# Pre-norm attention layers and mixture-of-experts feed-forward blocks in one kernel

A Trainium2 kernel in raw Bass, and a series of changes to it. Each change is traced through the code, then its result is given.

The kernel keeps the residual stream in `x_sb` as 32 tiles of 128 rows and runs a prologue, attention layers (`project`, `attend`, `finish_attention`) and expert layers (`route`, `experts`) over it. In `attend`, each of 16 steps handles four heads: TensorE forms scores from operands split into bf16 parts, ScalarE exponentiates them into the two-slot buffer `Ex`, and TensorE sums the value products in two PSUM banks. VectorE meanwhile takes the row maxima of the following step, and GpSimd masks the diagonal tiles of the causal kind. All ordering is by hand: every `Signal` wraps one semaphore, waits ask for `base + n`, and `close` moves `base` on by a phase's increments so that the next phase can reuse the semaphore.

## The inputs

The reference program's inputs, by name, type and shape:

~~~text
L0_attn_a_x: float32 [4, 1024, 128]
L0_attn_a_w_qkv: float32 [128, 384]
L0_attn_a_w_out: float32 [128, 128]
L0_attn_a_b_out: float32 [128]
L0_attn_b_Wq: float32 [128, 128]
L0_attn_b_bq: float32 [128]
L0_attn_b_Wk: float32 [128, 128]
L0_attn_b_bk: float32 [128]
L0_attn_b_Wv: float32 [128, 128]
L0_attn_b_bv: float32 [128]
L0_attn_b_Wo: float32 [128, 128]
L0_attn_b_bo: float32 [128]
L0_attn_b_decay_params: float32 [16, 2]
L0_attn_b_mix_weights: float32 [16, 2]
L0_ffn_router_w: float32 [128, 8]
L0_ffn_w_in: float32 [8, 128, 128]
L0_ffn_b_in: float32 [8, 128]
L0_ffn_w_out: float32 [8, 128, 128]
L0_ffn_b_out: float32 [8, 128]
L1_attn_a_Wqkv: float32 [384, 128]
L1_attn_a_bqkv: float32 [384]
L1_attn_a_Wgate: float32 [128, 128]
L1_attn_a_bgate: float32 [128]
L1_attn_a_Wout: float32 [128, 128]
L1_attn_a_bout: float32 [128]
L1_attn_a_pos_bias: float32 [68, 16]
L1_attn_a_offsets: int32 [68]
L1_attn_b_qw: float32 [128, 128]
L1_attn_b_kw: float32 [128, 128]
L1_attn_b_vw: float32 [128, 128]
L1_attn_b_ow: float32 [128, 128]
L1_ffn_router_w: float32 [128, 8]
L1_ffn_w1: float32 [8, 128, 128]
L1_ffn_w2: float32 [8, 128, 128]
L1_ffn_shared_gate_up: float32 [128, 256]
L1_ffn_shared_down: float32 [128, 128]
L1_ffn_shared_gate_w: float32 [128, 1]
~~~

## The kernel

This version passes the check below. Parts that the changes do not touch are left out, as marked.

~~~python
import concourse.bass as bass
from concourse import mybir
from contextlib import ExitStack
fp32 = mybir.dt.float32
bf16 = mybir.dt.bfloat16
i32 = mybir.dt.int32
ALU = mybir.AluOpType
ACT = mybir.ActivationFunctionType
AX = mybir.AxisListType
B, T, D = 4, 1024, 128
H, HD = 16, 8
E = 8
P = 128
TILES = B * T // P
TPB = T // P
CH = 512
TPC = CH // P
NCH = B * T // CH
G, GH = 4, 4
PARTS = 3
ROWS = PARTS * PARTS * HD
VW = HD + 1
NEG = -1.0e30
SCALE = float(HD) ** -0.5
EPS = 1e-5
LN_D = 32
NOFF = 68
TABX = 1920
ROWX = TABX + 127
class Signal:
    def __init__(self, sem):
        self.sem, self.base = sem, 1
    def __call__(self, n):
        return self.sem, self.base + n
    def close(self, total):
        self.base += total
def hybrid_program(nc, t, out):
    ctx = ExitStack()
    with ctx:
        used = {}
        def sb(name, shape, dt=fp32, where=ctx):
            used[name] = used.get(name, 0) + 1
            name += f"_{used[name]}" if used[name] > 1 else ""
            return where.enter_context(nc.sbuf_tensor(name, shape, dt))
        def dram(name, shape, dt=fp32):
            return nc.dram_tensor(name, shape, dt, kind="Internal").ap()
        signals = {}
        def sig(name):
            if name not in signals:
                signals[name] = Signal(ctx.enter_context(nc.semaphore(name)))
                nc.sync.sem_inc(signals[name].sem, 1)
            return signals[name]
        x_sb = sb("x_sb", [P, TILES + TPC, D])
        stats = sb("stats", [P, TILES, 6])
        meanvar = sb("meanvar", [P, TILES + TPC, 2])
        rstd = sb("rstd", [P, TILES + TPC])
        ident = sb("ident", [P, P])
        eps = sb("eps", [P, 1])
        xn = sb("xn", [P, 2, TPC, D])
        xTc = sb("xTc", [P, 2, CH])
        V_sb = sb("V_sb", [P, B, G, TPB, GH * VW])
        bank = [ctx.enter_context(nc.psum_tensor(f"bank{i}", [P, CH], fp32)) for i in range(8)]
        q3_d = dram("q3_d", [G * B, PARTS, LN_D * T], bf16)
        k3_d = dram("k3_d", [G * B, PARTS, LN_D * T], bf16)
        ol_d = dram("ol_d", [G * B * GH, VW, T])
        rl_d = dram("rl_d", [G * B * GH, T])
# ... lines 67 to 73 left out
        def at(ap, offset, dims):
            return bass.AP(ap.tensor, offset, dims)
        def prologue():
            W = T + 127
            with ExitStack() as mem:
# ... lines 79 to 111 left out
                LOADS = 10
# ... lines 113 to 132 left out
                @block.gpsimd
                def _(pool):
                    nc.gpsimd.memset(three[:], 1.0).then_inc(three_set.sem, 1)
                    nc.gpsimd.memset(V_sb[:], 1.0).then_inc(filled.sem, 1)
                    nc.gpsimd.memset(x_sb[:, TILES:TILES + TPC, :], 0.0).then_inc(filled.sem, 1)
                    nc.gpsimd.memset(meanvar[:, TILES:TILES + TPC, :], 0.0).then_inc(filled.sem, 1)
                    nc.gpsimd.memset(rstd[:, TILES:TILES + TPC], 1.0).then_inc(filled.sem, 1)
                    nc.gpsimd.memset(eps[:], EPS).then_inc(filled.sem, 1)
                @block.vector
                def _(v):
                    done = [0]
                    def step(ins):
                        done[0] += 1
                        ins.then_inc(vstep.sem, 1)
                        v.wait_ge(*vstep(done[0]))
                    v.wait_ge(*loaded(16 * LOADS))
                    step(nc.vector.tensor_scalar(clip[:], clip[:], 0.01, 0.9999, ALU.max, ALU.min))
                    nc.vector.tensor_reduce(mix_nmax[:], mixes[:], AX.X, ALU.max, negate=True).then_inc(clipped.sem, 1)
                    nc.vector.tensor_reduce(pb_nmax[:], pbT[:], AX.X, ALU.max, negate=True).then_inc(biasmax.sem, 1)
                    step(nc.vector.tensor_copy(off_f[:], off_i[:]))
                    nc.vector.tensor_scalar(hot[:, :, :], deltas[:, :, :], off_f[:, 0:1], None,
# ... lines 154 to 165 left out
                    for r in range(2):
                        for c, (a, b) in enumerate(cuts):
# ... lines 168 to 171 left out
                            step(nc.vector.tensor_scalar(esum[:, r, a:b], bank[k][64:64 + H, 0:b - a],
                                                         1e-18, None, ALU.max))
                    nc.vector.tensor_scalar(flag[:], count[:], 1.5, None, ALU.is_gt).then_inc(esum_ready.sem, 1)
                    v.wait_ge(*lse_done(1))
                    step(nc.vector.tensor_scalar(lse[:], lse[:], pb_nmax[:, 0:1], None, ALU.subtract))
# ... lines 177 to 182 left out
                def _(act):
                    act.wait_ge(*clipped(1))
                    nc.scalar.activation(lndp[:], clip[:], ACT.Ln).then_inc(logs.sem, 1)
                    nc.scalar.activation(mix_exp[:], mixes[:], ACT.Exp, bias=mix_nmax[:, 0:1]).then_inc(mixexp.sem, 1)
                    act.wait_ge(*biasmax(1))
                    nc.scalar.activation(pexp[:], pbT[:], ACT.Exp, bias=pb_nmax[:, 0:1]).then_inc(pbexp.sem, 1)
                    act.wait_ge(*logs(1))
                    for n in range(2):
                        nc.scalar.activation(power[:, n, :], dist[:], ACT.Exp, scale=lndp[:, n:n + 1]).then_inc(powers.sem, 1)
                    act.wait_ge(*esum_ready(1))
                    nc.scalar.activation(lse[:], esum[:], ACT.Ln).then_inc(lse_done.sem, 1)
                @block.tensor
                def _(pe):
                    pe.wait_ge(*loaded(16 * LOADS))
                    pe.wait_ge(*pbexp(1))
                    nc.tensor.transpose(bank[7][0:NOFF, 0:H], pexp[:], ident[0:H, 0:H]).then_inc(pexpT.sem, 1)
                    pe.wait_ge(*hot_ready(2))
                    for r in range(2):
                        for c, (a, b) in enumerate(cuts):
                            nc.tensor.matmul(bank[r * len(cuts) + c][0:96, 0:b - a], three[:], hot[:, r, a:b],
                                             start=True, stop=True).then_inc(sums.sem, 1)
        def norm_signals():
            return {n: sig("ln_" + n) for n in ("stats", "aggr", "std", "rstd", "norm", "transposed", "copied")}
        def close_norm(s):
            for n, total in (("stats", TILES // TPC), ("aggr", 1), ("std", 1), ("rstd", 1),
                             ("norm", NCH + 1), ("transposed", NCH + 1), ("copied", NCH + 1)):
                s[n].close(total)
        def vector_statistics(v, s):
            with v.Fori(0, TILES // TPC) as c:
                for k in range(TPC):
                    ins = nc.vector.bn_stats(stats[:, bass.ds(c * TPC + k, 1), :], x_sb[:, bass.ds(c * TPC + k, 1), :])
                ins.then_inc(s["stats"].sem, 1)
            v.wait_ge(*s["stats"](TILES // TPC))
            for n in range(TILES):
                ins = nc.vector.bn_aggr(meanvar[:, n, :], stats[:, n, :])
            ins.then_inc(s["aggr"].sem, 1)
            v.wait_ge(*s["std"](1))
            nc.vector.reciprocal(rstd[:, 0:TILES], rstd[:, 0:TILES]).then_inc(s["rstd"].sem, 1)
            v.wait_ge(*s["rstd"](1))
        def scalar_statistics(act, s):
            act.wait_ge(*s["aggr"](1))
            nc.scalar.activation(rstd[:, 0:TILES], meanvar[:, 0:TILES, 1], ACT.Sqrt,
                                 bias=eps[:, 0:1]).then_inc(s["std"].sem, 1)
        def vector_normalise(v, s, c, slot):
            v.wait_ge(*s["transposed"](c - 1 if not isinstance(c, int) or c > 1 else 0))
            for k in range(TPC):
                tile = c * TPC + k
                ins = nc.vector.tensor_scalar(
                    xn[:, slot, k, :], x_sb[:, tile, :] if isinstance(c, int) else x_sb[:, bass.ds(tile, 1), :],
                    meanvar[:, tile, 0:1] if isinstance(c, int) else meanvar[:, bass.ds(tile, 1), 0],
                    rstd[:, tile:tile + 1] if isinstance(c, int) else rstd[:, bass.ds(tile, 1)],
                    ALU.subtract, ALU.mult)
            ins.then_inc(s["norm"].sem, 1)
        def tensor_transpose(pe, s, c, slot):
            pe.wait_ge(*s["norm"](c + 1))
            pe.wait_ge(*s["copied"](c))
            for k in range(TPC):
                ins = nc.tensor.transpose(bank[0][:, k * P:(k + 1) * P], xn[:, slot, k, :], ident[:])
            ins.then_inc(s["transposed"].sem, 1)
        def project(cfg):
            rope, biased, gated = cfg["rope"], cfg["biased"], cfg["gated"]
            NQ = 4 if rope else 2
            with ExitStack() as mem:
# ... lines 246 to 264 left out
                def v_slot(b, half, k):
                    flat = V_sb[:, :, :, :, :].rearrange("p b g n c -> p b (g n c)")
                    tile = flat[:, bass.ds(b, 1), :].rearrange("p b (g n h d) -> p b g n h d", g=G, n=TPB, h=GH)
                    return tile[:, 0, :, half * TPC + k, :, 0:HD]
# ... lines 269 to 315 left out
                def _(act):
                    scalar_statistics(act, ln)
                    def copy_transposed(c, slot):
                        act.wait_ge(*ln["transposed"](c + 1))
                        if not isinstance(c, int):
                            act.wait_ge(*(g_made if gated else v_made)(c - 1))
                        nc.scalar.activation(xTc[:, slot, :], bank[0][:], ACT.Copy).then_inc(ln["copied"].sem, 1)
# ... lines 323 to 326 left out
                    with act.Fori(0, B) as b:
                        for half in range(2):
                            c = b * 2 + half
                            copy_transposed(c + 1, 1 - half)
                            for n in range(2):
# ... lines 332 to 344 left out
                                act.wait_ge(*stored[half](b * (16 * 2 * G)))
                                nc.scalar.activation(split[:, half, n, 0, :], full[:, n, :], ACT.Copy).then_inc(hi_ready.sem, 1)
                            if not biased:
                                act.wait_ge(*v_made(c + 1))
# ... lines 349 to 357 left out
                def _(v):
                    v.wait_ge(*loaded(16 * nloads))
                    if biased:
                        nc.vector.tensor_scalar(b_q[:], b_qk[:, 0:1], SCALE, None, ALU.mult).then_inc(scaled.sem, 1)
                    vector_statistics(v, ln)
                    vector_normalise(v, ln, 0, 0)
# ... lines 364 to 392 left out
                if rope:
                    @block.gpsimd
                    def _(pool):
                        with pool.Fori(0, B) as b:
                            for half in range(2):
                                c = b * 2 + half
                                for n in range(2):
                                    pool.wait_ge(*turned(2 * c + n + 1))
                                    pool.wait_ge(*r_ready(2 * c))
                                    nc.gpsimd.tensor_tensor(full[:, n, :], direct[:, n, :], partner[:, n, :],
                                                            ALU.add).then_inc(f_ready.sem, 1)
            close_norm(ln)
            for s, n in ((loaded, 16 * nloads), (scaled, int(biased)), (v_made, NCH), (g_made, NCH * gated),
                         (v_out, NCH), (g_out, NCH * gated), (turned, 2 * NCH * rope), (f_ready, 2 * NCH),
                         (hi_ready, 2 * NCH), (r_ready, 2 * NCH), (mid_ready, 2 * NCH), (lo_ready, 2 * NCH),
                         (stored[0], 16 * 2 * G * B), (stored[1], 16 * 2 * G * B)):
                s.close(n)
            for s in made:
                s.close(NCH)
        def attend(cfg):
            kind = cfg["kind"]
            full = kind == "decay"
            adds = kind == "sparse"
            STEPS = G * B
            units = [(I, j, 0 if full else max(0, P * j - CH * I))
                     for I in range(T // CH) for j in range(TPB if full else (CH // P) * (I + 1))]
            U = len(units)
            diagonal = [] if kind != "causal" else [u for u, (I, j, q0) in enumerate(units) if j >= (CH // P) * I]
            parts = [(h, i, m, min(CH, (T if full else P * (i + 1)) - CH * m))
                     for i in range(TPB) for h in range(GH) for m in range(T // CH) if full or P * (i + 1) > CH * m]
            NP = len(parts)
            share = [NP * u // (U - 1) for u in range(U)] + [NP]
            MW = TABX if full else T
            with ExitStack() as mem:
                QA = [sb(f"QA{i}", [ROWS + 1, GH, T], bf16, where=mem) for i in range(B)]
                KA = [sb(f"KA{i}", [ROWS + 1, GH, T], bf16, where=mem) for i in range(B)]
                Vt = [sb(f"Vt{i}", [P, TPB, GH * VW], where=mem) for i in range(B)]
                Ex = sb("Ex", [P, 2, GH, CH], where=mem)
                Ov = sb("Ov", [P, T // CH, CH], where=mem)
                mx = sb("mx", [P, GH * TPB, 2], where=mem)
                nmax = sb("nmax", [P, GH * TPB], where=mem)
                nrow = sb("nrow", [GH * TPB, P], bf16, where=mem)
                waste = sb("waste", [P, 2, CH], bf16, where=mem)
                ntab = GH if kind != "causal" else 1
                tab_f = sb("tab_f", [P, 1, MW], where=mem) if kind != "causal" else None
                tab_m = sb("tab_m", [P, ntab, MW], bf16, where=mem)
                tab_e = sb("tab_e", [P, GH, MW], where=mem) if kind != "causal" else None
                pick = sb("pick", [ROWS + 1, P], bf16, where=mem) if full else None
                ready = [sig(f"at_operands{i}") for i in range(B)]
                once = sig("at_constants")
                filled = sig("at_filled")
                tabf, tabm, tabe = sig("at_row_table"), sig("at_max_table"), sig("at_exp_table")
                m_scores, m_taken = sig("at_first_scores"), sig("at_maxima")
                m_seen, d_seen = sig("at_first_scores_seen"), sig("at_diagonal_seen")
                n_ready, n_turned, n_copied, n_stored = (sig("at_negated"), sig("at_negated_turned"),
                                                         sig("at_negated_copied"), sig("at_negated_stored"))
                scores, biased, lowered, exped, masked = (sig("at_scores"), sig("at_scores_biased"),
                                                          sig("at_scores_lowered"), sig("at_exp"), sig("at_masked"))
                summed, o_out, o_stored = sig("at_values_summed"), sig("at_output_copied"), [sig("at_output_stored0"), sig("at_output_stored1")]
                block = mem.enter_context(nc.Block())
                NLOAD = 2 + PARTS
                NONCE = B + (kind == "causal") + full
                S_BANKS, M_BANKS, O_BANKS = (0, 1, 2, 3), (4, 5), (6, 7)
                def step_of(g, b):
                    return g * B + b
                def over_steps(eng, body):
                    with eng.Fori(0, G - 1) as g:
                        for b in range(B):
                            body(g, b, False)
                    for b in range(B):
                        body(G - 1, b, b == B - 1)
                @block.sync
                def _(sp):
                    def load(g, b):
                        it = step_of(g, b)
                        base = it * (PARTS * LN_D * T)
                        sp.dma_start(QA[b][0:ROWS, :, :], at(q3_d, base, [[0, PARTS], [GH * T, PARTS * HD], [1, GH * T]])).then_inc(ready[b].sem, 16)
                        for r in range(PARTS):
                            sp.dma_start(KA[b][r * PARTS * HD:(r + 1) * PARTS * HD, :, :],
                                         at(k3_d, base + r * (LN_D * T), [[0, PARTS], [GH * T, HD], [1, GH * T]])).then_inc(ready[b].sem, 16)
                        flat = V_sb[:, b, :, :, :].rearrange("p g n c -> p g (n c)")
                        sp.dma_start(Vt[b][:, :, :].rearrange("p n c -> p (n c)"),
                                     flat[:, g, :] if isinstance(g, int) else flat[:, bass.ds(g, 1), :]).then_inc(ready[b].sem, 16)
                    if kind == "causal":
                        sp.dma_start(tab_m[:, 0, :], t["causal"]).then_inc(once.sem, 16)
                    for i in range(B):
                        sp.dma_start(KA[i][ROWS:ROWS + 1, :, :], t["ones"]).then_inc(once.sem, 16)
                    if full:
                        sp.dma_start(pick[:], t["pick"]).then_inc(once.sem, 16)
                    def load_tab_m(g):
                        for h in range(GH):
                            n = g * GH + h
                            sp.wait_ge(*tabm(n))
                            sp.dma_start(tab_f[:, 0, :], at(decay_t if full else biasr_t, n * (P * MW),
                                                            [[MW, P], [1, MW]])).then_inc(tabf.sem, 16)
                    def load_tab_e(g):
                        for h in range(GH):
                            if not isinstance(g, int) or g > 0:
                                sp.wait_ge(*biased(g * (B * U * GH)))
                            sp.dma_start(tab_e[:, h, :], at(decay_t if full else bias_t, (g * GH + h) * (P * MW),
                                                            [[MW, P], [1, MW]])).then_inc(tabe.sem, 16)
                    def store_row(b, it):
                        sp.wait_ge(*n_copied(it + 1))
                        sp.dma_start(QA[b][ROWS:ROWS + 1, :, :], nrow[:]).then_inc(n_stored.sem, 16)
# ... lines 497 to 505 left out
                    def body(g, b, last):
                        it = step_of(g, b)
                        more = not (isinstance(g, int) and g == G - 1)
                        def stores(I):
                            sp.wait_ge(*o_out(it * 2 + I + 1))
                            for h in range(GH):
                                sp.dma_start(at(ol_d, it * (GH * VW * T) + (h * VW * T + I * CH), [[T, VW], [1, CH]]),
                                             Ov[32 * h:32 * h + VW, I, :]).then_inc(o_stored[I].sem, 16)
# ... lines 514 to 524 left out
                    for I in range(2):
                        sp.wait_ge(*o_stored[I](16 * GH * STEPS))
                @block.tensor
                def _(pe):
                    def first_scores(g, b, lo, hi):
                        it = step_of(g, b)
                        for n in range(lo, hi):
                            h, i, m, width = parts[n]
                            if not (isinstance(it, int) and it == 0 and n < 2):
                                pe.wait_ge(*m_taken(it * NP + n - 1))
                            nc.tensor.matmul(bank[M_BANKS[n % 2]][:, 0:width], QA[b][0:ROWS, h, i * P:(i + 1) * P],
                                             KA[b][0:ROWS, h, m * CH:m * CH + width], start=True,
                                             stop=True).then_inc(m_scores.sem, 1)
                    def turn_maxima(it):
                        pe.wait_ge(*n_ready(it + 1))
                        nc.tensor.transpose(bank[M_BANKS[0]][0:GH * TPB, 0:P], nmax[:], ident[:]).then_inc(n_turned.sem, 1)
                    def values(g, b, u):
                        it = step_of(g, b)
                        I, j, q0 = units[u]
                        pe.wait_ge(*exped((it * U + u + 1) * GH))
                        if u in diagonal:
                            pe.wait_ge(*masked(it * len(diagonal) + diagonal.index(u) + 1))
                        first = u == 0 or units[u - 1][0] != I
                        lastu = u == U - 1 or units[u + 1][0] != I
                        if first:
                            if not (isinstance(it, int) and it == 0):
                                pe.wait_ge(*o_out(it * 2 - (1 if I == 0 and b > 0 else 0)))
                        for h in range(GH):
                            ins = nc.tensor.matmul(bank[O_BANKS[I]][32 * h:32 * h + VW, q0:CH],
                                                   Vt[b][:, j, h * VW:(h + 1) * VW], Ex[:, u % 2, h, 0:CH - q0],
                                                   start=first, stop=lastu)
                        ins.then_inc(summed.sem, 1)
                    def second_scores(g, b, u):
                        it = step_of(g, b)
                        I, j, q0 = units[u]
                        for h in range(GH):
                            n = (it * U + u) * GH + h
                            pe.wait_ge(*exped(n - GH + 1 if b > 0 or u > 0 else n - h))
                            nc.tensor.matmul(bank[S_BANKS[h]][:, 0:CH - q0],
                                             KA[b][0:ROWS + (not full), h, j * P:(j + 1) * P],
                                             QA[b][0:ROWS + (not full), h, I * CH + q0:(I + 1) * CH],
                                             start=True, stop=True).then_inc(scores.sem, 1)
                    def lower_scores(g, b, u):
                        it = step_of(g, b)
                        I, j, q0 = units[u]
                        for h in range(GH):
                            pe.wait_ge(*biased((it * U + u) * GH + h + 1))
                            nc.tensor.matmul(bank[S_BANKS[h]][:, :], pick[:], QA[b][0:ROWS + 1, h, I * CH:(I + 1) * CH],
                                             start=False, stop=True, skip_group_check=True).then_inc(lowered.sem, 1)
# ... lines 574 to 600 left out
                def _(act):
                    def copy_row(it):
                        act.wait_ge(*n_turned(it + 1))
                        if not (isinstance(it, int) and it == 0):
                            act.wait_ge(*n_stored(16 * it))
                        nc.scalar.activation(nrow[:], bank[M_BANKS[0]][0:GH * TPB, 0:P], ACT.Copy).then_inc(n_copied.sem, 1)
                    copy_row(0)
                    def copy_output(it, I):
                        act.wait_ge(*summed(it * U + [n for n, x in enumerate(units) if x[0] == I][-1] + 1))
                        if not (isinstance(it, int) and it == 0):
                            act.wait_ge(*o_stored[I](it * (16 * GH)))
                        nc.scalar.activation(Ov[:, I, :], bank[O_BANKS[I]][:], ACT.Copy).then_inc(o_out.sem, 1)
                    def body(g, b, last):
                        it = step_of(g, b)
                        for u in range(U):
                            I, j, q0 = units[u]
                            for h in range(GH):
                                n = (it * U + u) * GH + h
                                act.wait_ge(*(scores if kind == "causal" else lowered if full else biased)(n + 1))
                                if h == 0 and b + u > 0:
                                    act.wait_ge(*summed(it * U + u - 1))
                                elif h == 0:
                                    act.wait_ge(*summed(it * U))
                                nc.scalar.activation(Ex[:, u % 2, h, 0:CH - q0], bank[S_BANKS[h]][:, 0:CH - q0],
                                                     ACT.Exp).then_inc(exped.sem, 1)
                            if u > 1 and units[u - 2][0] != units[u - 1][0]:
                                copy_output(it, 0)
# ... lines 628 to 632 left out
                def _(v):
# ... lines 634 to 636 left out
                    v.wait_ge(*filled(1))
                    if kind == "causal":
                        v.wait_ge(*once(16 * NONCE))
                    def convert_tables(g):
                        for h in range(GH):
                            n = g * GH + h
                            v.wait_ge(*tabf(16 * (n + 1)))
                            nc.vector.tensor_copy(tab_m[:, h, :], tab_f[:, 0, :]).then_inc(tabm.sem, 1)
                        v.wait_ge(*tabm(g * GH + GH))
                    def maxima(it, lo, hi):
                        for n in range(lo, hi):
                            h, i, m, width = parts[n]
                            if not (isinstance(it, int) and it == 0 and n < 2):
                                v.wait_ge(*m_taken(it * NP + n - 1))
                            v.wait_ge(*m_scores(it * NP + n + 1))
                            v.sem_inc(m_seen.sem, 1)
                            c0 = CH * m + (TPB - 1 - i) * P
                            tab = tab_m[:, h if kind != "causal" else 0, c0:c0 + width]
                            nc.vector.tensor_tensor_reduce(out=waste[:, n % 2, 0:width], in0=bank[M_BANKS[n % 2]][:, 0:width],
                                                           in1=tab, scale=1.0, scalar=NEG * 1e8,
                                                           op0=ALU.mult if full else ALU.add, op1=ALU.max,
                                                           accum_out=mx[:, h * TPB + i, m:m + 1]).then_inc(m_taken.sem, 1)
                    def negate(it):
                        v.wait_ge(*m_taken((it + 1) * NP))
                        if not (isinstance(it, int) and it == 0):
                            v.wait_ge(*n_turned(it))
                        nc.vector.tensor_reduce(nmax[:], mx[:], AX.X, ALU.max, negate=True).then_inc(n_ready.sem, 1)
                    if kind != "causal":
                        convert_tables(0)
                    maxima(0, 0, NP)
                    negate(0)
                    def body(g, b, last):
# ... lines 669 to 675 left out
                        for u in range(U):
                            if kind != "causal":
                                I, j, q0 = units[u]
                                c0 = CH * I + q0 - P * j + (TABX - T if full else 0)
                                for h in range(GH):
                                    n = (it * U + u) * GH + h
                                    v.wait_ge(*scores(n + 1))
                                    s = bank[S_BANKS[h]][:, 0:CH - q0]
                                    nc.vector.tensor_tensor(s, s, tab_e[:, h, c0:c0 + CH - q0],
                                                            ALU.mult if full else ALU.add).then_inc(biased.sem, 1)
                            if not last:
                                maxima(it + 1, share[u], share[u + 1])
                                if u == U - 2:
                                    negate(it + 1)
                    over_steps(v, body)
                if diagonal:
                    @block.gpsimd
                    def _(pool):
                        def body(g, b, last):
                            it = step_of(g, b)
                            for k, u in enumerate(diagonal):
                                pool.wait_ge(*exped((it * U + u + 1) * GH))
                                pool.sem_inc(d_seen.sem, 1)
                                tile = Ex[:, u % 2, :, 0:P]
                                nc.gpsimd.affine_select(out=tile, in_=tile, compare_op=ALU.is_ge, fill=0.0, base=0,
                                                        pattern=[[0, GH], [1, P]], channel_multiplier=-1).then_inc(masked.sem, 1)
                        over_steps(pool, body)
            D8 = len(diagonal)
            other = kind != "causal"
            for s in ready:
                s.close(16 * NLOAD * G)
            for s, n in ((once, 16 * NONCE), (filled, 1), (tabf, 16 * GH * G * other),
                         (tabm, GH * G * other), (tabe, 16 * GH * G * other), (m_scores, NP * STEPS), (m_taken, NP * STEPS),
                         (n_ready, STEPS), (n_turned, STEPS), (n_copied, STEPS), (n_stored, 16 * STEPS),
                         (scores, U * GH * STEPS), (biased, U * GH * STEPS * other), (lowered, U * GH * STEPS * full),
                         (exped, U * GH * STEPS), (masked, D8 * STEPS), (m_seen, NP * STEPS), (d_seen, D8 * STEPS), (summed, U * STEPS), (o_out, 2 * STEPS),
                         (o_stored[0], 16 * GH * STEPS), (o_stored[1], 16 * GH * STEPS)):
                s.close(n)
        def finish_attention(cfg):
            gated, biased = cfg["gated"], cfg["out_biased"]
            with ExitStack() as mem:
                den = sb("den", [P, CH], where=mem)
                inv = sb("inv", [P, CH], where=mem)
                w_o = sb("w_o", [P, P], where=mem)
                b_o = sb("b_o", [P, P], where=mem)
                O = sb("O", [P, 2, T], where=mem)
                R = sb("R", [P, 2, T], where=mem)
                N = sb("N", [P, 2, T], where=mem)
                loaded, den_in = sig("fa_loaded"), sig("fa_denominators")
                inverted, inv_stored = sig("fa_inverted"), sig("fa_inverses_stored")
                o_in = [sig("fa_output0"), sig("fa_output1")]
# ... lines 727 to 729 left out
                NL = 1 + biased
# ... lines 731 to 770 left out
                if biased:
                    @block.gpsimd
                    def _(pool):
                        pool.wait_ge(*loaded(16 * NL))
                        for c in range(NCH):
                            dst = x_sb[:, c * TPC:(c + 1) * TPC, :]
                            nc.gpsimd.tensor_tensor(dst, dst, b_o[:, :].unsqueeze(1).to_broadcast([P, TPC, D]),
                                                    ALU.add).then_inc(bias_added.sem, 1)
# ... lines 779 to 796 left out
        def route(cfg, mem_xT, weight):
            shared = cfg["shared"]
            NR = E + shared
            with ExitStack() as mem:
# ... lines 801 to 815 left out
                def _(sp):
                    sp.dma_start(w_r[:], cfg["w_r"]).then_inc(loaded.sem, 16)
                    sp.dma_start(number[:], t["number"].partition_broadcast(P)).then_inc(loaded.sem, 16)
                @block.tensor
                def _(pe):
# ... lines 821 to 833 left out
                def _(act):
                    scalar_statistics(act, ln)
                    def copy_transposed(c, slot):
                        act.wait_ge(*ln["transposed"](c + 1))
                        if not isinstance(c, int):
                            act.wait_ge(*made(c - 1))
                            act.wait_ge(*xT_kept(c - 1))
                        nc.scalar.activation(xTc[:, slot, :], bank[0][:], ACT.Copy).then_inc(ln["copied"].sem, 1)
                    copy_transposed(0, 0)
                    with act.Fori(0, NCH // 2) as cc:
                        for half in range(2):
                            c = cc * 2 + half
                            copy_transposed(c + 1, 1 - half)
                            act.wait_ge(*ln["copied"](c + 1))
                            nc.scalar.activation(mem_xT[:, bass.ds(c * CH, CH)], xTc[:, half, :], ACT.Copy).then_inc(xT_kept.sem, 1)
                    act.wait_ge(*shift_ready(1))
                    nc.scalar.activation(shifted[:], shifted[:], ACT.Exp).then_inc(exp_ready.sem, 1)
# ... lines 851 to 866 left out
                    def chained(ins):
                        done[0] += 1
                        ins.then_inc(step.sem, 1)
                        v.wait_ge(*step(done[0]))
# ... lines 871 to 903 left out
        def experts(cfg, xT, weight):
            shared = cfg["shared"]
            NR = E + shared
            NE = E + shared
            act_fn = ACT.Silu if shared else ACT.Gelu_apprx_tanh
            with ExitStack() as mem:
# ... lines 910 to 922 left out
                NL = 2 if shared else 3 + TPC
                ADDS = NE * TPC + (not shared)
                H_BANKS, GATE_BANK, UP_BANK, Y_BANKS, B_BANK = (0, 1), 2, 3, (4, 5), 6
                @block.sync
                def _(sp):
                    sp.dma_start(w_up[:], cfg["w_up"].rearrange("p (e f) -> p e f", f=P)).then_inc(loaded.sem, 16)
                    sp.dma_start(w_down[:], cfg["w_down"].rearrange("p (e f) -> p e f", f=P)).then_inc(loaded.sem, 16)
                    if not shared:
                        sp.dma_start(b_up[:], cfg["b_up"]).then_inc(loaded.sem, 16)
                        sp.wait_ge(*filled(1))
                        for k in range(TPC):
                            sp.dma_start(b_down[k * E:(k + 1) * E, k * P:(k + 1) * P], cfg["b_down"]).then_inc(loaded.sem, 16)
                if not shared:
                    @block.gpsimd
                    def _(pool):
                        nc.gpsimd.memset(b_down[:], 0.0).then_inc(filled.sem, 1)
                        nc.gpsimd.memset(wst[:], 0.0).then_inc(filled.sem, 1)
                        pool.wait_ge(*filled(2))
                        with pool.Fori(0, NCH // 2) as cc:
                            for half in range(2):
                                c = cc * 2 + half
                                pool.wait_ge(*turned(cc * 2))
                                nc.gpsimd.tensor_copy(wst[:, half, 0:TPC * E].rearrange("p (n e) -> p n e", e=E),
                                                      weight[:, bass.ds(c * TPC, TPC), 0:E]).then_inc(staged.sem, 1)
# ... lines 947 to 949 left out
                    def down_products(c, half, e):
                        d = half * NE + e
                        pe.wait_ge(*(active(c * E + e + 1) if e < E else gated(c + 1)))
                        pe.wait_ge(*added_before(c, half, e))
                        for k in range(TPC):
                            ins = nc.tensor.matmul(bank[Y_BANKS[d % 2]][:, k * P:(k + 1) * P],
                                                   h[:, d % 2, k * P:(k + 1) * P], w_down[:, e, :], start=True, stop=True)
                        ins.then_inc(down.sem, 1)
                    def added_before(c, half, e):
                        if e >= 2:
                            return added(c * ADDS + (e - 1) * TPC)
                        return added(c * ADDS if half == 0 else c * ADDS - (not shared) - (1 - e) * TPC)
# ... lines 962 to 987 left out
                def _(act):
                    act.wait_ge(*loaded(16 * NL))
                    with act.Fori(0, NCH // 2) as cc:
                        for half in range(2):
                            c = cc * 2 + half
                            for e in range(E):
                                n, d = c * NE + e, half * NE + e
                                act.wait_ge(*up(c * E + e + 1))
                                act.wait_ge(*down(n - 1 if e >= 2 or half else c * NE))
                                if shared:
                                    ins = nc.scalar.activation(h[:, d % 2, :], bank[H_BANKS[e % 2]][:], act_fn)
# ... lines 999 to 1041 left out
        def epilogue():
            with ExitStack() as mem:
                stored = sig("x_stored")
                block = mem.enter_context(nc.Block())
                @block.sync
                def _(sp):
                    sp.dma_start(out.rearrange("(n p) f -> p n f", p=P), x_sb[:, 0:TILES, :]).then_inc(stored.sem, 16)
                    sp.wait_ge(*stored(16))
        gate_sb = [None]
        def attention(cfg):
            with ExitStack() as mem:
                if cfg["gated"]:
                    gate_sb[0] = sb("gate_sb", [P, B * T], where=mem)
                project(cfg)
                attend(cfg)
                finish_attention(cfg)
        def moe(cfg):
            with ExitStack() as mem:
                xT = sb("xT", [P, B * T], where=mem)
                weight = sb("weight", [P, TILES, E + 1], where=mem)
                route(cfg, xT, weight)
                experts(cfg, xT, weight)
# ... lines 1064 to 1080 left out
def kernel(**inputs):
# ... lines 1082 to 1084 left out
    def get(name):
        return np.asarray(inputs[name])
    perm = np.array([(GH * g + h) * HD + d for g in range(G) for d in range(HD) for h in range(GH)])
    swap = np.array([(GH * g + h) * HD + (d ^ 1) for g in range(G) for d in range(HD) for h in range(GH)])
    def side_by_side(*parts):
        return np.ascontiguousarray(np.concatenate(parts, axis=1))
    def column(*rows):
        return np.ascontiguousarray(np.stack(rows, axis=1))
    def experts(w):
        return np.ascontiguousarray(w.transpose(1, 0, 2).reshape(P, -1))
    f32, half_type = np.float32, mybir.dt.np(bf16)
    a = {}
    a["x"] = np.ascontiguousarray(get("L0_attn_a_x").reshape(B * T, D))
    a["ident"] = np.eye(P, dtype=f32)
    cols = np.arange(T) - (T - P)
    a["causal"] = np.where(cols[None, :] > np.arange(P)[:, None], f32(NEG), f32(0)).astype(half_type)
    a["ones"] = np.ones((1, GH * T), dtype=half_type)
    pick = np.zeros((ROWS + 1, P), dtype=f32)
    pick[ROWS] = 1
    a["pick"] = pick.astype(half_type)
    a["dist"] = np.abs(np.arange(ROWX) - (T - 1)).astype(f32)[None, :]
    a["delta"] = (np.arange(T + 127) - 127).astype(f32)[None, :]
    a["deltar"] = (T - 1 - np.arange(T + 127)).astype(f32)[None, :]
    a["number"] = (E - np.arange(E)).astype(f32)[None, :]
    inv_freq = (f32(1) / (f32(10000) ** (np.arange(0, HD, 2).astype(f32) / f32(HD)))).astype(f32)
    angle = (np.arange(T).astype(f32)[:, None] * inv_freq[None, :]).astype(f32).astype(np.float64)
    dims = np.array([d for g in range(G) for d in range(HD) for h in range(GH)])
    cos = np.cos(angle)[:, dims // 2].T
    sin = (np.sin(angle)[:, dims // 2] * np.where(dims % 2, 1.0, -1.0)[None, :]).T
    a["turn"] = np.ascontiguousarray(np.concatenate([cos * SCALE, cos, sin * SCALE, sin], axis=1).astype(f32))
    wq, wk, wv = np.split(get("L0_attn_a_w_qkv"), 3, axis=1)
    a["w0"] = side_by_side(wq[:, perm], wk[:, perm], wv)
    a["wo0"], a["bo0"] = get("L0_attn_a_w_out"), get("L0_attn_a_b_out")[None, :]
    a["w1"] = side_by_side(get("L0_attn_b_Wq").T[:, perm], get("L0_attn_b_Wk").T[:, perm], get("L0_attn_b_Wv").T)
    bq, bk = get("L0_attn_b_bq"), get("L0_attn_b_bk")
    a["bqk1"] = column(bq[perm], bk[perm], bk)
    a["bv1"] = get("L0_attn_b_bv")[None, :]
    a["wo1"], a["bo1"] = np.ascontiguousarray(get("L0_attn_b_Wo").T), get("L0_attn_b_bo")[None, :]
    a["decay"], a["mix"] = get("L0_attn_b_decay_params"), get("L0_attn_b_mix_weights")
# ... lines 1124 to 1143 left out
    for name, value in a.items():
        value = np.ascontiguousarray(value)
        arrays[f"in_{name}"] = value
        tensors[name] = nc.dram_tensor(f"in_{name}", value.shape, mybir.dt.from_np(value.dtype), kind="ExternalInput").ap()
    out = nc.dram_tensor("out_x", (B * T, D), fp32, kind="ExternalOutput").ap()
# ... lines 1149 to 1152 left out
~~~

## The check

Each version is built for the chip and then run in the instruction-level simulator with its race detector on. The run must end, and the outputs must be finite and agree with the reference within bounds. A version can fail by a data race (a PSUM bank conflict among them), a semaphore race, a deadlock, NaN or inf, wrong values, a read of memory that it has not written, or a refusal by the build. The simulator fills memory that was never written with NaN and refuses most reads of bytes that still belong to an earlier tile.

## Change 1, to the kernel above

~~~diff
--- before.py
+++ after.py
@@ -414,10 +414,14 @@
             full = kind == "decay"
             adds = kind == "sparse"
             STEPS = G * B
-            units = [(I, j, 0 if full else max(0, P * j - CH * I))
-                     for I in range(T // CH) for j in range(TPB if full else (CH // P) * (I + 1))]
+            def key_tiles(I):
+                if full:
+                    return list(range(TPB))
+                return [0] + [j for j in range(TPC * I, TPC * (I + 1)) if j] + list(range(1, TPC * I))
+            units = [(I, j, 0 if full else max(0, P * j - CH * I)) for I in range(T // CH) for j in key_tiles(I)]
             U = len(units)
-            diagonal = [] if kind != "causal" else [u for u, (I, j, q0) in enumerate(units) if j >= (CH // P) * I]
+            chunk_end = [u == U - 1 or units[u + 1][0] != units[u][0] for u in range(U)]
+            diagonal = [] if kind != "causal" else [u for u, (I, j, q0) in enumerate(units) if j >= TPC * I]
             parts = [(h, i, m, min(CH, (T if full else P * (i + 1)) - CH * m))
                      for i in range(TPB) for h in range(GH) for m in range(T // CH) if full or P * (i + 1) > CH * m]
             NP = len(parts)
~~~

The change reorders the key tiles of each non-decay query chunk so that tile 0 comes first, the diagonal tiles next and the earlier tiles last, and adds an unused list `chunk_end`. Two things are to be checked: whether the `start=first` matmul in `values` covers every column that later units accumulate into, and whether `masked` counts still pair each diagonal unit with its `Ex` slot.

For causal and sparse, `key_tiles(0)` gives 0, 1, 2, 3 and `key_tiles(1)` gives 0, 4, 5, 6, 7, 1, 2, 3. `U` stays 12 and the second chunk begins at u = 4. `first` is true at u = 0 and u = 4, both with j = 0 and `q0` = 0, so the `start=first` matmul writes columns 0 to 511 of `bank[O_BANKS[I]]`. Head h writes from partition `32 * h`, its own quadrant. The PSUM page of the Trainium skill says a later matmul adds where the bit is set; all 512 columns are set, so every later unit adds, whatever its `q0`.

`diagonal` is recomputed from `units` as 0 to 3 and 5 to 8, still eight entries, and GpSimd and `values` index the same list. In step 0, unit 5 is masked after `exped` 24 in `Ex[:, 1, :, 0:P]`, and `values` waits for `masked` 5 before reading slot 1. ScalarE refills that slot at unit 7 only after `summed` 6, which includes unit 5's products and hence its mask. `copy_output(it, 0)` still falls at u = 5 and waits for the first four units. Each pairing holds.

Verdict: it passes the check.

Result: the version passed the check.

## Change 2, to the kernel above

~~~diff
--- before.py
+++ after.py
@@ -29,7 +29,7 @@
 ROWX = TABX + 127
 class Signal:
     def __init__(self, sem):
-        self.sem, self.base = sem, 1
+        self.sem, self.base = sem, 0
     def __call__(self, n):
         return self.sem, self.base + n
     def close(self, total):
@@ -48,7 +48,6 @@
         def sig(name):
             if name not in signals:
                 signals[name] = Signal(ctx.enter_context(nc.semaphore(name)))
-                nc.sync.sem_inc(signals[name].sem, 1)
             return signals[name]
         x_sb = sb("x_sb", [P, TILES + TPC, D])
         stats = sb("stats", [P, TILES, 6])
~~~

The change sets the starting base of every `Signal` to 0 and removes the single `sem_inc` that `sig` issued when it created a semaphore. Two things are to be checked: whether thresholds that subtract, such as `transposed` at `c - 1` in `vector_normalise`, stay at or above zero, and whether each `close` total equals the increments made, so that reused semaphores start at their new base.

Waits take their threshold from `__call__`, which returns `self.base + n`. The diff takes one from the threshold and one from the count, so a wait on n still needs n producer increments. In `vector_normalise` an integer c of 0 or 1 waits on 0. `route` copies chunk 0 ahead of its loop and `c + 1` = 1 to 8 inside it, nine in all, the `NCH + 1` that `close_norm` books on `norm`, `transposed` and `copied`; looped chunks therefore wait on 0 to 7. `summed(it * U + u - 1)` is 0 at step 0, u = 1. `exped(n - GH + 1 ...)` needs b or u above 0, so it is at least 1. `o_out` subtracts only where b > 0. No printed threshold falls below zero.

`over_steps` runs its body 3 * 4 + 4 = 16 times, which is `STEPS`. `maxima(0, 0, NP)` and the 15 bodies that are not last give `NP * STEPS` on `m_taken` and `m_seen`; `negate` gives 16 on `n_ready`; GpSimd gives `D8 * STEPS` on `masked` and `d_seen`. `stats` gets 8, equal to `TILES // TPC`. These totals match `close`, and the diff changes no producer increment and no total, so a reused semaphore stands at its new base.

Verdict: it passes the check.

Result: the version passed the check.

## Change 3, on top of change 1

~~~diff
--- before.py
+++ after.py
@@ -29,7 +29,7 @@
 ROWX = TABX + 127
 class Signal:
     def __init__(self, sem):
-        self.sem, self.base = sem, 1
+        self.sem, self.base = sem, 0
     def __call__(self, n):
         return self.sem, self.base + n
     def close(self, total):
~~~

The change sets the starting base of every `Signal` to 0 and leaves in place the `sem_inc` that `sig` issues when it creates a semaphore. Two things are to be checked: whether `m_scores` can reach the threshold in `maxima` only after the matmul that fills the bank being read, and whether `loaded(16 * LOADS)` in `prologue` is reached only after every load has fully landed.

`sig` still issues `nc.sync.sem_inc(signals[name].sem, 1)`, but the base is now 0, so every count runs one ahead of its thresholds. In `maxima` the first wait is `m_scores(it * NP + n + 1)` with it = 0 and n = 0, a threshold of 1. The creation increment alone meets it, whether or not `first_scores` has filled bank 4. `loaded(16 * LOADS)` asks for 160, which 159 load increments and the creation increment reach. The DMA page of the Trainium skill says only the full 16 shows that a transfer has landed, so this place is open too.

A third wait gives way first. ScalarE's prologue function opens with `act.wait_ge(*clipped(1))`, threshold 1, also met by creation. The intended producer is VectorE's `tensor_reduce` into `mix_nmax`, which stands behind `loaded` and the clamp of `clip`. ScalarE therefore runs `nc.scalar.activation(lndp[:], clip[:], ACT.Ln)` with no load wait ahead of it, while VectorE is still held until 159 load increments arrive. Nothing orders the load of `clip` ahead of this read, so its bytes can be read before they are written. `maxima` belongs to `attend`, which uses the `V_sb` that `prologue` fills, so it comes later.

Verdict: it reads memory that it has not written, or goes out of bounds.

Result: the version read memory that it had not written, or went out of bounds.

~~~text
RuntimeError: Attempt to read data for sbuf tensor clip (id: 16) accessed memory that's uninitialized
~~~
